# A change to a kernel

A Trainium2 kernel in raw Bass. Each change is traced through the code before it is run; then its result is given, and at the end why.

## The inputs

From the reference program:

~~~python
kernel_name = 'mk_gnn_resnorm_d4_gnn_r8_561e7b'
~~~

The reference program's inputs, by name, type and shape:

~~~text
x: float32 [12500, 16]
src: int32 [412500]
dst: int32 [412500]
edge_attr_16: float32 [412500, 16]
edge_type_8: int32 [412500]
L0_gnn_edge_emb: float32 [8, 256]
L0_gnn_w_ih: float32 [48, 16]
L0_gnn_w_hh: float32 [48, 16]
L0_gnn_b_ih: float32 [48]
L0_gnn_b_hh: float32 [48]
L1_gnn_We: float32 [16, 256]
L1_gnn_be: float32 [256]
L1_gnn_bias: float32 [16]
L2_gnn_W1: float32 [8, 16, 16]
L2_gnn_root1: float32 [16, 16]
L2_gnn_b1: float32 [16]
L2_gnn_W2: float32 [8, 16, 16]
L2_gnn_root2: float32 [16, 16]
L2_gnn_b2: float32 [16]
L3_gnn_W1: float32 [64, 32]
L3_gnn_b1: float32 [64]
L3_gnn_W2: float32 [16, 64]
L3_gnn_b2: float32 [16]
~~~

## The kernel

This version passes the check below. Parts that the changes do not touch are left out, as marked.

~~~python
from contextlib import ExitStack, contextmanager
import concourse.bass as bass
import concourse.mybir as mybir
import numpy as np
F32, I32, BF16 = mybir.dt.float32, mybir.dt.int32, mybir.dt.bfloat16
F16, F8, I16 = mybir.dt.float16, mybir.dt.float8e4, mybir.dt.int16
ALU = mybir.AluOpType
ACT = mybir.ActivationFunctionType
AX = mybir.AxisListType
P = 128
N_NODES = 12500
N_EDGES = 412500
D = 16
TYPES = 8
# ... lines 15 to 24 left out
Q = 4
QUADS = -(-BLOCKS // Q)
C = 5
SPARE = 3
SECOND = 32
STEPS = 7
CT = STEPS * C
ROUNDS = CT
PER_CHUNK = 1873
ATTR_TILES = TILES
GROUP = 320
GROUPS = N_NODES // GROUP
SELF = GROUPS
NT = GROUPS + 1
BATCH = 10
BATCHES = NT // BATCH
# ... lines 41 to 46 stand in the diff
ST_KIND = ST_SEL + NT * P
ST_CODE = ST_KIND + NT * 8
ST_SELT = ST_CODE + NT * 4
ST_BYTES = ST_SELT + NT * P
NOWHERE = 1000000.0
ATTR_SHARE = 18
SORT_SHARE = 15
# ... lines 54 to 57 left out
AW = D + 1
# ... lines 59 to 61 left out
EVEN = "the count is even, and the loop goes by twos"
assert all(n * PER_CHUNK >> 16 == n // CT for n in range(TILES + CT)) and (TILES + CT) * PER_CHUNK < 1 << 24
# ... lines 64 to 68 left out
    sb = lambda name, shape, dt=F32: ctx.enter_context(nc.sbuf_tensor(name, shape, dt))
# ... lines 70 to 78 left out
    m.upper_b = sb("upper_b", [P, P], BF16)
    m.ones_b = sb("ones_b", [P, P], BF16)
# ... lines 81 to 83 left out
    m.first = sb("first", [P, BLOCKS])
# ... lines 85 to 91 left out
    m.last = sb("last", [1, BLOCKS], I32)
# ... lines 93 to 112 left out
    sb = lambda name, shape, dt=F32: ctx.enter_context(nc.sbuf_tensor(name, shape, dt))
# ... lines 114 to 131 left out
def load_and_constants(nc, m, e, a, tables, rec, spills):
    with ExitStack() as ctx:
        sb = lambda name, shape, dt=F32: ctx.enter_context(nc.sbuf_tensor(name, shape, dt))
# ... lines 135 to 137 left out
        row = [sb(f"row{n}", [P, P]) for n in range(3)]
# ... lines 139 to 154 left out
        need = sb("need", [1, QUADS, Q])
# ... lines 156 to 172 left out
        with nc.Block() as block:
            @block.sync
            def _(sp):
# ... lines 176 to 187 left out
                whole = (BLOCKS - 1) * P
                sp.dma_start(m.x[:, 0:BLOCKS - 1, 0:D],
                             a["x"][0:whole, :].rearrange("(b p) f -> p b f", p=P)).then_inc(x_in, 16)
                sp.dma_start(m.x[0:LAST_NODES, BLOCKS - 1, 0:D], a["x"][whole:N_NODES, :]).then_inc(x_in, 16)
# ... lines 192 to 195 left out
                for r in rec:
                    sp.dma_start(r[0:SLOTS, :].rearrange("(b p j) f -> p b (j f)", p=P, j=NT),
                                 wide_zero[:, :].unsqueeze(1).to_broadcast([P, QUADS, NT * RW])).then_inc(zeroed, 16)
                    n += 1
                for spill in spills:
                    w = spill.shape[1]
                    sp.dma_start(spill.rearrange("(b p) f -> p b f", p=P),
                                 wide_zero[:, 0:w].unsqueeze(1).to_broadcast([P, BLOCKS + 1, w])).then_inc(zeroed, 16)
# ... lines 204 to 206 left out
            def small_loads():
# ... lines 208 to 236 left out
                for p in range(3):
                    for side in range(2):
                        at = (3 * side + p) * (D + 1)
                        for n in range(2):
                            part = (n + side) % 2
# ... lines 242 to 305 left out
            def _(dve):
                v = nc.vector
                count = [0]
                def link(ins):
                    count[0] += 1
                    ins.then_inc(dve_step, 1)
                    dve.wait_ge(dve_step, count[0])
# ... lines 313 to 345 left out
                v.tensor_reduce(ends[:, 1, :], has2[:, :, :], AX.X, ALU.max).then_inc(ends_ready, 1)
# ... lines 347 to 412 left out
                link(v.tensor_scalar(e.key[:, :], ia, float(P * NT), None, ALU.mult))
                link(v.tensor_tensor(e.key[:, :], e.key[:, :], fa[:, :], ALU.add))
                link(v.tensor_scalar(fa[:, :], e.fields[:, :, 1], float(N_NODES), NOWHERE, ALU.is_ge, ALU.mult))
                link(v.tensor_tensor(e.key[:, :], e.key[:, :], fa[:, :], ALU.add))
                link(v.tensor_copy(m.ident_h[:, :], m.ident[:, :]))
                link(v.tensor_copy(m.upper_b[:, :], m.upper[:, :]))
                v.memset(m.ones_b[:, :], 1.0)
def sort_pass(nc, m, e, attr, rec, lines, stream, tail):
    with ExitStack() as ctx:
        sb = lambda n, shape, dt=F32: ctx.enter_context(nc.sbuf_tensor(f"sort_{n}", shape, dt))
# ... lines 423 to 442 stand in the diff
        cols = sb("cols", [P, 2, 2, 3, NT], F16)
        square = sb("square", [P, 2, NT])
        cols_t = sb("cols_t", [3 * NT, 2, P], F16)
        rows_all = sb("rows", [SECOND + 3, NT, 2, P], F16)
        rows = [rows_all[at:at + 3, :, :, :] for at in (0, SECOND)]
# ... lines 448 to 453 left out
        spill_i = sb("spill_i", [1, Q], I32)
        spill_sum = [sb(f"spill_sum{k}", [1, Q]) for k in range(2)]
        zero_rec = sb("zero_rec", [P, RW])
        ends_room = m.own48.rearrange("p b k f -> p (b k f)").bitcast(F8)
        sources = sb("sources", [P, 2, 2, SORT_SHARE], BF16)
        lo1 = [ends_room[:, h * SORT_SHARE * P:(h + 1) * SORT_SHARE * P].rearrange("p (t n) -> p t n", n=P) for h in range(2)]
# ... lines 460 to 486 stand in the diff
                "sources_taken", "ends_made", "ends_summed", "hist_done", "rows_done"))
        landed = [m.dma_sem(f"sort_landed{k}") for k in range(2)]
# ... lines 489 to 495 stand in the diff
        SEL_T = SPREAD * ROW_GROUPS
        GROUPS_ALL = SEL_T + ROW_GROUPS
        MIDDLE = SPREAD * P // 2
        def quad_end(eng, n):
            return eng.value_load(m.quad_chunks[0:1, bass.ds(n + 1, 1)], min_val=1, max_val=1 << 14)
        def quad_range(eng, n):
            i0 = eng.value_load(m.quad_chunks[0:1, bass.ds(n, 1)], min_val=0, max_val=1 << 14)
            i1 = eng.value_load(m.quad_chunks[0:1, bass.ds(n + 1, 1)], min_val=1, max_val=1 << 14)
            return i0, i1
# ... lines 505 to 507 left out
        def chunk_tiles(t0, i, i0):
            local = nc.s_assert_within(i - i0, 0, TILES // CT, skip_runtime_bounds_check_because=BOUNDED) & LOCAL
            at = nc.s_assert_within(t0 + local * CT, 0, TILES - CT, skip_runtime_bounds_check_because=BOUNDED)
            return bass.ds(at, CT)
        def side_of(i):
            return bass.ds(i & 1, 1)
        def hots(h):
            return made[:, h, :].bitcast(F8)
        def tiles_of(n):
            w, first = n // ROW_GROUPS, WIDE * (n % ROW_GROUPS)
# ... lines 518 to 520 left out
        with nc.Block() as block:
            @block.sync
            def _(sp):
                def quad_of(n):
                    i0, i1 = quad_range(sp, n)
                    return i0, i1, first_tiles(sp, n)
                def load_attrs(quad):
                    i0, i1, t0 = quad
                    with sp.Fori(i0, i1) as i:
                        sp.wait_ge(attr_in, i * (16 * Q))
                        sp.sem_inc(sp_passed, 1)
                        sp.wait_ge(scattered, i + 1)
# ... lines 533 to 562 left out
                def move_blocks(n, blocks):
                    i1 = quad_end(sp, n)
                    sp.wait_ge(scattered, i1 + 2)
# ... lines 566 to 579 left out
                with sp.Fori(0, QUADS - 2) as n:
                    ahead = quad_of(n + 2)
                    move_blocks(n, Q)
                    load_attrs(ahead)
# ... lines 584 to 586 left out
                for q in range(Q):
                    n = sp.value_load(m.spill[0:1, Q + 1 + q:Q + 2 + q], min_val=0, max_val=TILES * P)
                    at = nc.s_assert_within(n + SLOTS, 0, TRASH, skip_runtime_bounds_check_because=BOUNDED)
                    sp.dma_start(rec[q][bass.ds(at, P), :], zero_rec[:, :]).then_inc(wiped, 16)
                sp.wait_ge(wiped, 16 * Q)
                sp.wait_ge(stored, (BLOCKS + 2) * 32)
            @block.gpsimd
            def _(pool):
# ... lines 595 to 617 stand in the diff
                    scatter(1, u * 2 + 1, u * (ROUNDS * 16 * Q), False)
                    scatter(0, u * 2 + 2, u * (ROUNDS * 16 * Q) + ROUNDS * 16 * Q, False)
                for k in range(2):
                    pool.wait_ge(landed[k], pairs * (ROUNDS * 16 * Q) + (ROUNDS + 1 - k >> 1) * (16 * Q))
                    pool.sem_inc(passed, 1)
                pool.sem_inc(scattered, 1)
            @block.scalar
            def _(act):
                act.sem_inc(scattered, 2)
                act.wait_ge(ring_made, READY)
                ones = m.iota[:, 1:2].unsqueeze(1).to_broadcast([P, Q, CT])
                def quad_of(n):
                    i0, i1 = quad_range(act, n)
                    return i0, i1, first_tiles(act, n)
                def fill(quad):
                    i0, i1, t0 = quad
                    with act.Fori(i0, i1) as i:
# ... lines 635 to 640 left out
                        last.then_inc(fields_ready, 1)
# ... lines 642 to 645 left out
                def take_rows(b, h):
                    act.wait_ge(stored, b * 32 + 32)
                    act.sem_inc(act_passed, 1)
                    now = hots(h)
                    by_window = now[:, 0:GROUPS * SPREAD * P].rearrange("p (j k n) -> p j k n", k=SPREAD, n=P)
                    for n in range(GROUPS_ALL):
                        w, first, count = tiles_of(n)
# ... lines 653 to 665 left out
                def take_blocks(first, blocks):
                    take_cols(first)
                    for q in range(blocks):
                        if q + 1 < blocks:
                            take_cols(first + q + 1)
                        take_rows(first + q, q & 1)
                for n in range(2):
                    fill(quad_of(n))
                with act.Fori(0, QUADS - 2) as n:
                    ahead = quad_of(n + 2)
                    take_blocks(n * Q, Q)
                    fill(ahead)
                take_blocks((QUADS - 2) * Q, Q)
                take_blocks((QUADS - 1) * Q, BLOCKS - (QUADS - 1) * Q)
# ... lines 680 to 713 stand in the diff
                    for what in range(2):
                        last = mm(ps_cols[:, what, :], cols[:, h, what, :, :].rearrange("p r j -> p (r j)"), m.ident_h[:, :],
                                  start=True, stop=True, skip_group_check=True)
                    last.then_inc(cols_turned, 1)
                def spread(b, h, turns):
                    pe.wait_ge(rows_in[h], turns * 16 + 16)
                    pe.sem_inc(pe_passed, 1)
                    for n in range(GROUPS_ALL):
                        w, first, count = tiles_of(n)
# ... lines 723 to 725 left out
                        for k in range(0, count, 4):
                            end = min(count, k + 4)
                            last = mm(row_bank(n)[:, k:end, :], windows[h][:, w, :], rows[h][:, first + k:first + end, what, :],
# ... lines 729 to 759 left out
                    spread(b, b & 1, b >> 1)
                    count_sources(b, b & 1)
                    end_rows()
                mm(hist, m.zeros[:, 0:P], m.zeros[:, 0:BLOCKS], start=False, stop=True, skip_group_check=True)\
                    .then_inc(hist_done, 1)
# ... lines 765 to 772 stand in the diff
                for c in range(C):
                    spare = SPARE - 1 if c == C - 1 else c & 1
                    v.tensor_scalar(trash[:, :, c], m.trash_row[:, :].to_broadcast([P, Q]), float(spare * P), None,
                                    ALU.add).then_inc(ring_made, 1)
                v.tensor_scalar(row_first[:, :], m.first[:, 0:QUADS], float(NT), None, ALU.mult).then_inc(ring_made, 1)
                for q in range(Q):
                    v.tensor_scalar(key_bias[:, :, q], m.minus_first[:, 0:QUADS], 3.0 * NT, -float(q * P * NT), ALU.mult, ALU.add)\
# ... lines 780 to 790 left out
                for h, at in enumerate((0, SECOND)):
# ... lines 792 to 797 left out
                                         m.ident[at:at + 3, at + 1:at + 2], ALU.add))
                    link(v.tensor_tensor(line_at[:, 0:SPREAD + 1], line_at[:, 0:SPREAD + 1],
                                         line_at[:, SPREAD + 1:SPREAD + 2].to_broadcast([3, SPREAD + 1]), ALU.subtract))
                    for w in range(SPREAD + 1):
                        link(v.tensor_scalar(windows[h][:, w, :], m.iota[at:at + 3, :], line_at[:, SPREAD + 2:SPREAD + 3],
# ... lines 803 to 823 stand in the diff
                        ins.then_inc(step, 1)
# ... lines 825 to 898 stand in the diff
                    dve.sem_inc(dve_passed, 1)
                    for k, (out, w) in enumerate(((hi1, BLOCKS), (lo1, P))):
                        shape = [P, SORT_SHARE, w]
                        last = v.tensor_tensor(out[h], sources[:, h, k, :].unsqueeze(2).to_broadcast(shape),
                                               m.iota[:, 0:w].unsqueeze(1).to_broadcast(shape), ALU.is_equal, saturate=False)
                    last.then_inc(ends_made, 1)
                def columns(b, h):
# ... lines 906 to 908 left out
                    v.tensor_scalar(x[:, 0, :], recb[:, h, :, D + 1:D + 2].squeeze(2), -float(MIDDLE), None, ALU.add)
# ... lines 910 to 915 left out
                    v.tensor_tensor(cols[:, h, :, 1, :], square[:, :, :], cols[:, h, :, 0, :], ALU.subtract).then_inc(codes_made, 1)
                def build(b, h):
                    now = hots(h)
                    mine = bass.ds(b * SORT_SHARE + ATTR_SHARE * BLOCKS, SORT_SHARE)
                    v.tensor_copy(sources[:, h, 0, :], m.src_hi[:, mine])
                    v.tensor_copy(sources[:, h, 1, :], m.src_lo[:, mine]).then_inc(sources_taken, 1)
# ... lines 922 to 969 left out
def spill_pass(nc, m, name, rec, table, sums, wide, by_attr):
    cols = wide * D + (0 if by_attr else TYPES)
    with ExitStack() as ctx:
        sb = lambda n, shape, dt=F32: ctx.enter_context(nc.sbuf_tensor(f"{name}_{n}", shape, dt))
# ... lines 974 to 982 left out
        place = sb("place", [P, 1])
# ... lines 984 to 987 left out
        src_ready, turned, same_made, outer_made, sums_ready, place_made, out_ready, step, passed = (
            sem(n) for n in ("src_ready", "turned", "same_made", "outer_made", "sums_ready", "place_made", "out_ready",
                             "step", "passed"))
        rec_in, landed, added = (m.dma_sem(f"{name}_{n}") for n in ("rec_in", "landed", "added"))
        def count(eng):
            return [0] + [eng.value_load(m.spill[0:1, q:q + 1], min_val=1, max_val=TILES * Q) for q in range(1, Q + 1)]
        def total(eng):
            return eng.value_load(m.spill[0:1, Q:Q + 1], min_val=1, max_val=TILES * Q)
        with nc.Block() as block:
            @block.sync
            def _(sp):
                n = count(sp)
                for q in range(Q):
                    with sp.Fori(n[q], n[q + 1]) as i:
                        sp.wait_ge(out_ready, i + 1)
                        sp.sem_inc(passed, 1)
                        at = nc.s_assert_within((i - n[q]) * P + SLOTS, 0, TRASH, skip_runtime_bounds_check_because=BOUNDED)
                        sp.dma_start(recs[:, :], rec[q][bass.ds(at, P), :]).then_inc(rec_in, 16)
            @block.gpsimd
            def _(pool):
                n = total(pool)
                with pool.Fori(0, n) as i:
                    pool.wait_ge(src_ready, i + 1)
                    pool.sem_inc(passed, 1)
                    nc.gpsimd.indirect_dma_start(
                        out=xg[:, :], out_offset=None, in_=table,
                        in_offset=bass.IndirectOffsetOnAxis(ap=src[:, 0:1], axis=0)).then_inc(landed, 16)
                    pool.wait_ge(out_ready, i + 2)
                    pool.wait_ge(added, i * 16)
                    pool.sem_inc(passed, 1)
                    nc.gpsimd.indirect_dma_start(
                        out=sums, out_offset=bass.IndirectOffsetOnAxis(ap=out_idx[:, 0:1], axis=0),
                        in_=out_rows[:, :], in_offset=None, compute_op=ALU.add).then_inc(added, 16)
# ... lines 1021 to 1041 left out
            def _(dve):
# ... lines 1043 to 1046 left out
                with dve.Fori(0, n) as i:
                    dve.wait_ge(rec_in, i * 16 + 16)
                    v.tensor_copy(src[:, :], recs[:, D + 4:D + 5]).then_inc(src_ready, 1)
                    if not by_attr:
                        v.tensor_scalar(outer[:, cols - TYPES:cols], m.iota[:, 1:1 + TYPES], recs[:, D + 3:D + 4], None,
                                        ALU.is_equal).then_inc(step, 1)
# ... lines 1053 to 1064 left out
                    v.tensor_tensor(place[:, :], recs[:, D + 2:D + 3], place[:, :], ALU.add).then_inc(place_made, 1)
                    dve.wait_ge(landed, i * 16 + 16)
                    kinds = recs[:, 0:AW] if by_attr else outer[:, cols - TYPES:cols]
                    v.tensor_tensor(outer[:, 0:wide * D].rearrange("p (w f) -> p w f", f=D),
                                    kinds.unsqueeze(2).to_broadcast([P, wide, D]),
                                    xg[:, :].unsqueeze(1).to_broadcast([P, wide, D]), ALU.mult).then_inc(outer_made, 1)
def kind_pass(nc, m, name, stream, spilled, layer, by_count=None, count=False, weights=(), width=D):
# ... lines 1072 to 1074 left out
    with ExitStack() as ctx:
        sb = lambda n, shape, dt=F32: ctx.enter_context(nc.sbuf_tensor(f"{name}_{n}", shape, dt))
# ... lines 1077 to 1079 left out
        hot = [sb(f"hot{q}", [P, chunks_in[q] * P // 2], BF16) for q in range(BATCHES)]
# ... lines 1081 to 1097 left out
        (gathered, taken, expanded, added, finished, own_made, own_turned, turned_out, multiplied,
         step, passed, rows_ready, pe_passed, dve_passed, act_passed) = (
            sem(n) for n in ("gathered", "taken", "expanded", "added", "finished", "own_made", "own_turned", "turned_out",
# ... lines 1101 to 1104 left out
        with nc.Block() as block:
            @block.sync
            def _(sp):
                def load_hot(b, q):
                    at, n = q * BATCH * SPREAD * P // 2, chunks_in[q] * P // 2
                    sp.dma_start(hot[q][:, :], stream[bass.ds(b, 1), :, at:at + n].squeeze(0)).then_inc(hot_in[q], 16)
# ... lines 1111 to 1118 left out
                def next_block(b, b2, h):
                    for q in range(BATCHES):
                        sp.wait_ge(gathered, b * BATCHES + q + 1)
                        sp.sem_inc(passed, 1)
                        load_hot(b2, q)
                        sp.wait_ge(expanded, b * BATCHES + q + 3)
                        sp.sem_inc(passed, 1)
                        load_kind(b2, q)
                        sp.wait_ge(added, b * BATCHES + q + 3)
                        sp.sem_inc(passed, 1)
                        load_sel(b2, q)
                        if q == 0 and h is not None:
                            sp.wait_ge(finished, b + 2)
                            sp.sem_inc(passed, 1)
# ... lines 1133 to 1150 left out
            def _(pe):
                mm = nc.tensor.matmul
                def gather(b, q, h):
                    now = hots(hot[q])
                    pe.wait_ge(taken, b * BATCHES + q + 1)
# ... lines 1156 to 1168 left out
                def scatter(b, q, h):
                    now = hots(sel[q])
# ... lines 1171 to 1191 left out
                pe.sem_inc(taken, 2)
# ... lines 1193 to 1210 left out
            def _(act):
                def take(b, q, h):
# ... lines 1213 to 1218 left out
                    nc.scalar.copy(feats[q & 1][:, :, :, :].rearrange("p j k f -> p (j k f)"), got[q & 1][:, 0:BATCH * 3 * D])\
                        .then_inc(taken, 1)
# ... lines 1221 to 1245 left out
            def _(dve):
                v = nc.vector
                def expand(b, q, h):
                    kinds = hots(kind[q]).rearrange("p (j t) -> p j t", t=TYPES)
                    shape = [P, BATCH, TYPES, 3, D]
                    dve.wait_ge(taken, b * BATCHES + q + 3)
# ... lines 1252 to 1255 left out
                    v.tensor_tensor(full[q & 1][:, :, 0:cols].rearrange("p j (t k f) -> p j t k f", t=TYPES, k=3),
                                    feats[q & 1][:, :, :, :].unsqueeze(2).to_broadcast(shape),
                                    masks[q & 1][:, :, :, :].unsqueeze(3).to_broadcast(shape), ALU.mult).then_inc(expanded, 1)
# ... lines 1259 to 1290 left out
def attr_pass(nc, m, name, stream, rec, spilled, weights):
# ... lines 1292 to 1294 left out
    with ExitStack() as ctx:
        sb = lambda n, shape, dt=F32: ctx.enter_context(nc.sbuf_tensor(f"{name}_{n}", shape, dt))
# ... lines 1297 to 1308 left out
        away = sb("away", [P, share, BLOCKS + P], BF16)
# ... lines 1310 to 1318 left out
        (gathered, taken, expanded, added, finished, own_made, own_turned, turned_out, multiplied, lo_made, passed,
         rows_ready, pe_passed, hist_made, hist_summed, src_taken, pool_passed, away_made) = (
            sem(n) for n in ("gathered", "taken", "expanded", "added", "finished", "own_made", "own_turned", "turned_out",
# ... lines 1322 to 1326 left out
        with nc.Block() as block:
            @block.sync
            def _(sp):
# ... lines 1330 to 1339 left out
                with nc.Fori(0, QUADS - 1, engines=[sp.engine], hint_back_edge=True) as n:
                    b = n * Q
                    for k in range(Q):
                        sp.wait_ge(added, (b + k) * BATCHES + BATCHES + 2)
                        sp.sem_inc(passed, 1)
                        load(n + (k + 2) // Q, (k + 2) % Q)
                        sp.wait_ge(finished, b + k + 3)
                        sp.sem_inc(passed, 1)
# ... lines 1348 to 1351 left out
            def _(pool):
                g = nc.gpsimd
                with nc.Fori(0, BLOCKS, 2, engines=[pool.engine], hint_back_edge=True) as pair:
                    b = nc.s_assert_within(pair, 0, BLOCKS - 2, skip_runtime_bounds_check_because=EVEN)
                    for h in range(2):
                        now = bass.ds((b + h) * share + first_tile, share)
                        pool.wait_ge(hist_made, b + h + 1)
                        g.tensor_copy(src_hi[:, h, :], m.src_hi[:, now]).then_inc(src_taken, 1)
                        g.tensor_copy(src_lo[:, h, :], m.src_lo[:, now]).then_inc(src_taken, 1)
            @block.tensor
            def _(pe):
                mm = nc.tensor.matmul
                def histogram(b, h):
                    pe.wait_ge(hist_made, b + 3)
                    for n in range(share):
                        last = mm(hist[:, :], ends1[h][:, n, BLOCKS:], ends1[h][:, n, 0:BLOCKS], start=False, stop=False,
                                  skip_group_check=True)
                    last.then_inc(hist_summed, 1)
                def gather(b, q, h):
                    now = hots(h)
                    pe.wait_ge(taken, b * BATCHES + q + 1)
# ... lines 1373 to 1425 left out
                mm(hist[:, :], m.zeros[:, 0:P], m.zeros[:, 0:BLOCKS], start=False, stop=True,
                   skip_group_check=True).then_inc(multiplied, 1)
            @block.scalar
            def _(act):
                def source_hots(b, h):
# ... lines 1431 to 1437 left out
                    nc.scalar.activation(ends1[h][:, :, :], away[:, :, :], ACT.Relu, bias=m.iota[:, 1:2], scale=-1.0).then_inc(hist_made, 1)
# ... lines 1439 to 1459 left out
            def _(dve):
# ... lines 1461 to 1464 left out
                def expand(b, q, h):
                    js = slice(q * BATCH, (q + 1) * BATCH)
                    shape = [P, BATCH, AW, D]
                    dve.wait_ge(gathered, b * BATCHES + q + 1)
                    dve.wait_ge(added, b * BATCHES + q + 1)
                    v.tensor_reduce(feats[q & 1][:, :, :], got[q & 1][:, 0:BATCH * 3 * D].rearrange("p (j k f) -> p j f k", k=3, f=D),
                                    AX.X, ALU.add).then_inc(taken, 1)
# ... lines 1472 to 1503 left out
def split_pass(nc, m, name, first=False):
# ... lines 1505 to 1507 left out
        step = sem("step")
# ... lines 1509 to 1523 left out
def node_pass(nc, m, name, body, table_out=None):
    with ExitStack() as ctx:
        sb = lambda n, shape, dt=F32: ctx.enter_context(nc.sbuf_tensor(f"{name}_{n}", shape, dt))
# ... lines 1527 to 1529 left out
        step, to_act, from_act, x_ready = (sem(n) for n in ("step", "to_act", "from_act", "x_ready"))
        x_out = m.dma_sem(f"{name}_x_out")
        asked = []
        with nc.Block() as block:
            @block.vector
            def _(dve):
                v = nc.vector
                count = [0]
# ... lines 1538 to 1569 left out
def relu_pass(nc, m, table_out):
    h_ready, h_out = m.dma_sem("h_ready"), m.dma_sem("h_out")
    with nc.sbuf_tensor("h_keep", [P, BLOCKS, D], F32) as keep, nc.Block() as block:
# ... lines 1573 to 1586 left out
        step, to_act, from_act = (sem(n) for n in ("step", "to_act", "from_act"))
# ... lines 1588 to 1612 left out
def spill_sheaf_pass(nc, m, rec, table, sums):
    with ExitStack() as ctx:
        sb = lambda n, shape, dt=F32: ctx.enter_context(nc.sbuf_tensor(f"x4_{n}", shape, dt))
# ... lines 1616 to 1619 left out
        idx = sb("idx", [P, 2], I32)
# ... lines 1621 to 1632 left out
        part = sb("part", [P, 2, D])
# ... lines 1634 to 1636 left out
        place = sb("place", [P, 2])
# ... lines 1638 to 1644 left out
        ones_made, ids_ready, idx_ready, turned, x_ready, hid_in_psum, hid_ready, v_ready, same_made, msg_made, sums_ready, \
            place_made, out_ready, step, passed = (
                sem(n) for n in ("ones_made", "ids_ready", "idx_ready", "turned", "x_ready", "hid_in_psum", "hid_ready", "v_ready",
                                 "same_made", "msg_made", "sums_ready", "place_made", "out_ready", "step", "passed"))
        rec_in, landed, added = (m.dma_sem(f"x4_{n}") for n in ("rec_in", "landed", "added"))
        LINKS = 17
        def total(eng):
            return eng.value_load(m.spill[0:1, Q:Q + 1], min_val=1, max_val=TILES * Q)
        with nc.Block() as block:
# ... lines 1654 to 1663 left out
            def _(pool):
                n = total(pool)
                with nc.Fori(0, n, engines=[pool.engine], hint_back_edge=True) as i:
                    pool.wait_ge(idx_ready, i + 1)
                    pool.sem_inc(passed, 1)
                    for k in range(2):
                        nc.gpsimd.indirect_dma_start(
                            out=xg[:, k, :], out_offset=None, in_=table,
                            in_offset=bass.IndirectOffsetOnAxis(ap=idx[:, k:k + 1], axis=0)).then_inc(landed, 16)
# ... lines 1673 to 1681 left out
            def _(pe):
                mm, tr = nc.tensor.matmul, nc.tensor.transpose
# ... lines 1684 to 1717 left out
            def _(dve):
# ... lines 1719 to 1722 left out
                with nc.Fori(0, n, engines=[dve.engine], hint_back_edge=True) as i:
                    done = [0]
# ... lines 1725 to 1767 left out
def slot_sheaf_pass(nc, m, stream, tail):
    K3 = 3 * (D + 1)
    BT = 8
    NB = NT // BT
    SUB = 4
    NS = NT // SUB
    SET = (0, 1, 2, 0, 1)
    with ExitStack() as ctx:
        sb = lambda n, shape, dt=F32: ctx.enter_context(nc.sbuf_tensor(f"sheaf_{n}", shape, dt))
# ... lines 1777 to 1784 left out
        side = [sb(f"side{w}", [P, 3 * K3], BF16) for w in range(2)]
# ... lines 1786 to 1805 left out
        part = sb("part", [P, BT, 2, D])
# ... lines 1807 to 1825 left out
        LINKS = 10
# ... lines 1827 to 1833 left out
        with nc.Block() as block:
# ... lines 1835 to 1948 left out
            def _(pe):
                mm = nc.tensor.matmul
# ... lines 1951 to 2116 left out
                    def need(number):
                        dve.wait_ge(step, n * LINKS + number + 3)
# ... lines 2119 to 2174 left out
        part = [ctx.enter_context(nc.sbuf_tensor(f"part{k}", [P, BLOCKS, D], F32)) for k in range(2)]
# ... lines 2176 to 2234 left out
def gnn_kernel(nc, a, out):
    dram = lambda name, shape, dt=F32: nc.dram_tensor(name, shape, dt, kind="Internal").ap()
# ... lines 2237 to 2239 left out
    rec = [dram(f"rec{q}", (TRASH + SPARE * P, RW)) for q in range(Q)]
# ... lines 2241 to 2296 left out
~~~

## The check

Each version is built for the chip and then run in the instruction-level simulator with its race detector on. The run must end, and the outputs must be finite and agree with the reference within bounds. A version can fail by a data race, a semaphore race, a deadlock, NaN or inf, wrong values, a read of memory that it has not written, or a refusal by the build. The simulator fills memory that was never written with NaN and refuses most reads of bytes that still belong to an earlier tile. The race detector takes semaphore waits and drains, with what follows from them, as order. Queue order serves between TensorE's matmuls and transposes, except in the row-tile case below; on another engine it does not order a compute instruction's write after an earlier compute instruction's read, whatever the distance. It also counts as data races, when nothing orders them, two engines on one PSUM bank and 32-partition quadrant, reads included; two matmuls from different row tiles of one tiling mode into one bank and quadrant; and two Pool instructions in which different Q7 cores both read or both write the same 16 partitions, the cores being counted from each operand's start partition. A wait on an engine's compute instruction covers its earlier compute instructions. Most reads of SBUF or PSUM bytes last written under another tensor's name are refused, padding included.

## Change 1, to the kernel above

~~~diff
--- before.py
+++ after.py
@@ -41,6 +41,7 @@
 SPREAD = 3
 HOTS = GROUPS * SPREAD + 1
 SLOTS = QUADS * P * NT
+FAR = 32
 TRASH = SLOTS + TILES * P
 RW = D + 5
 ST_SEL = HOTS * P
@@ -423,20 +424,20 @@
         pb = lambda n, shape: ctx.enter_context(nc.psum_tensor(f"sort_{n}", shape, F32))
         sem = ctx.enter_context(stage_semaphores(nc, "sort"))
         ring = sb("ring", [P, 2, Q, CT, RW])
-        idx = sb("idx", [P, 2, STEPS, Q, C], I32)
+        idx = sb("idx", [P, 2, Q, CT], I32)
         keys = sb("keys", [P, Q, CT])
         key_bias = sb("key_bias", [P, QUADS, Q])
-        hot_all = sb("hot", [P, 2, 2, Q // 2 * (C + 1) * NT], BF16)
-        hots_of = hot_all.rearrange("p a w (q c g) -> p a w q c g", q=Q // 2, c=C + 1)
+        hots_of = sb("hot", [P, Q, CT, NT], BF16)
+        own_sum = sb("own_sum", [P, Q, NT], BF16)
         row_first = sb("row_first", [P, QUADS])
         row = sb("row", [P, NT])
         base = sb("base", [P, Q, NT])
-        before = sb("before", [P, Q, C, NT])
-        rank, off, inside, here, slot, away, part, whole, over = (
-            sb(n, [P, Q, C]) for n in ("rank", "off", "inside", "here", "slot", "away", "part", "whole", "over"))
-        late_wide = sb("late", [P, Q * (C + 1)], BF16)
-        late_of = late_wide.rearrange("p (q c) -> p q c", q=Q)
-        late = late_of[:, :, 0:C]
+        before = [sb(f"before{k}", [P, Q, C, NT]) for k in range(2)]
+        rank, off, inside, here, slot = (sb(n, [P, Q, CT]) for n in ("rank", "off", "inside", "here", "slot"))
+        late_wide, ahead_a, ahead_b = (sb(n, [P, Q, FAR + CT], BF16) for n in ("late", "ahead_a", "ahead_b"))
+        late = late_wide[:, :, FAR:]
+        late_sum = sb("late_sum", [P, Q], BF16)
+        over_base = sb("over_base", [P, Q])
         late_base = sb("late_base", [P, Q])
         trash = sb("trash", [P, Q, C])
         recb = sb("recb", [P, 2, NT, RW])
@@ -460,27 +461,22 @@
         hi_at = 2 * SORT_SHARE * P
         hi1 = [ends_room[:, hi_at + h * SORT_SHARE * BLOCKS:hi_at + (h + 1) * SORT_SHARE * BLOCKS]
                .rearrange("p (t n) -> p t n", n=BLOCKS) for h in range(2)]
-        HALF = Q // 2
         ps_count = pb("ps_count", [P, 2, 2, 512])
-        ps_sums = ps_count[:, :, :, 0:HALF * (C + 1) * NT].rearrange("p a w (q c g) -> p a w q c g", q=HALF, c=C + 1)
-        ps_before = ps_sums[:, :, :, :, 0:C, :]
-        ps_total = ps_sums[:, :, :, :, C, :]
+        ps_before, ps_total = (ps_count[:, 0, w, 0:Q * NT] for w in range(2))
         ps_late_all = pb("ps_late", [P, 512])
         ps_cols = ps_late_all[0:3 * NT, P:3 * P].rearrange("p (w n) -> p w n", w=2)
-        ps_late_sums = ps_late_all[:, 0:Q * (C + 1)].rearrange("p (q c) -> p q c", q=Q)
-        ps_late = ps_late_sums[:, :, 0:C]
-        ps_late_total = ps_late_sums[:, :, C]
+        ps_late, ps_late_total = (ps_late_all[:, w * Q:(w + 1) * Q] for w in range(2))
         ps_rows = pb("ps_rows", [P, 2, 4, P])
         ps_hist = pb("ps_hist", [P, 512])
         hist = ps_hist[:, 0:BLOCKS]
         row_banks = [ps_rows.rearrange("p w k n -> p (w k) n")]
         row_banks += [ps_count[:, a, :, :].rearrange("p w (k n) -> p (w k) n", n=P) for a in range(2)]
-        (keys_ready, fields_ready, idx_ready, scattered, hot_made, counted, taken, late_made, late_counted, step,
+        (keys_ready, fields_ready, idx_ready, scattered, hot_made, counted, late_made, late_counted, step,
          rows_ready, rows_taken, codes_made, built, passed, sp_passed, base_made, ring_made, spill_made,
          dve_passed, pe_passed, act_passed, x_made, squares_made, kinds_made, cols_turned, cols_taken, line_made,
          sources_taken, ends_made, ends_summed, hist_done, rows_done) = (
             sem(n) for n in (
-                "keys_ready", "fields_ready", "idx_ready", "scattered", "hot_made", "counted", "taken", "late_made",
+                "keys_ready", "fields_ready", "idx_ready", "scattered", "hot_made", "counted", "late_made",
                 "late_counted", "step", "rows_ready", "rows_taken", "codes_made", "built", "passed", "sp_passed",
                 "base_made", "ring_made", "spill_made", "dve_passed", "pe_passed",
                 "act_passed", "x_made", "squares_made", "kinds_made", "cols_turned", "cols_taken", "line_made",
@@ -489,7 +485,6 @@
         attr_in, rec_in, lines_out, stored, wiped = (
             m.dma_sem(f"sort_{n}") for n in ("attr_in", "rec_in", "lines_out", "stored", "wiped"))
         rows_in = [m.dma_sem(f"sort_rows_in{h}") for h in range(2)]
-        LINKS = 14
         READY = 5 + C + Q
         WIDE = 8
         ROW_GROUPS = NT // WIDE
@@ -595,23 +590,21 @@
                 def scatter(side, chunk, rounds, first):
                     pool.wait_ge(fields_ready, chunk + 1)
                     pool.sem_inc(passed, 1)
-                    for s in range(STEPS):
-                        pool.wait_ge(idx_ready, chunk * STEPS + (s + 1))
-                        pool.sem_inc(passed, 1)
-                        for c in range(C):
-                            at = s * C + c
-                            set_of = (at + side) & 1
-                            before_it = rounds + (at + side * ROUNDS >> 1) * (16 * Q)
-                            if not first or at > 1:
-                                pool.wait_ge(landed[set_of], before_it)
-                                if at == 1:
-                                    pool.sem_inc(scattered, 1)
-                                else:
-                                    pool.sem_inc(passed, 1)
-                            for q in range(Q):
-                                nc.gpsimd.indirect_dma_start(
-                                    out=rec[q], out_offset=bass.IndirectOffsetOnAxis(ap=idx[:, side, s, q, c:c + 1], axis=0),
-                                    in_=ring[:, side, q, at, :], in_offset=None).then_inc(landed[set_of], 16)
+                    pool.wait_ge(idx_ready, chunk + 1)
+                    pool.sem_inc(passed, 1)
+                    for at in range(CT):
+                        set_of = (at + side) & 1
+                        before_it = rounds + (at + side * ROUNDS >> 1) * (16 * Q)
+                        if not first or at > 1:
+                            pool.wait_ge(landed[set_of], before_it)
+                            if at == 1:
+                                pool.sem_inc(scattered, 1)
+                            else:
+                                pool.sem_inc(passed, 1)
+                        for q in range(Q):
+                            nc.gpsimd.indirect_dma_start(
+                                out=rec[q], out_offset=bass.IndirectOffsetOnAxis(ap=idx[:, side, q, at:at + 1], axis=0),
+                                in_=ring[:, side, q, at, :], in_offset=None).then_inc(landed[set_of], 16)
                 pairs = pool.value_load(m.quad_chunks[0:1, QUADS + 1:QUADS + 2], min_val=1, max_val=1 << 13)
                 scatter(0, 0, 0, True)
                 with pool.Fori(0, pairs) as u:
@@ -680,34 +673,21 @@
             @block.tensor
             def _(pe):
                 mm = nc.tensor.matmul
-                def count(a, s):
-                    now = slice(s & 1, (s & 1) + 1)
-                    pe.wait_ge(hot_made, a + (s + 1))
-                    pe.wait_ge(taken, a + (s + 1 if s else 2))
-                    for w in range(2):
-                        mm(ps_count[:, now, w, 0:HALF * (C + 1) * NT].squeeze(1), m.upper_b[:, :],
-                           hot_all[:, now, w, :].squeeze(1), start=True, stop=False, skip_group_check=True)
-                        for d in range(1, C + 1):
-                            last = mm(ps_sums[:, now, w, :, d:C + 1, :].squeeze(1), m.ones_b[:, :],
-                                      hots_of[:, now, w, :, 0:C + 1 - d, :].squeeze(1), start=False, stop=d == C,
-                                      skip_group_check=True)
-                    last.then_inc(counted, 1)
-                def count_late(a, s):
-                    pe.wait_ge(late_made, a + (s + 1))
-                    mm(ps_late_all[:, 0:Q * (C + 1)], m.upper_b[:, :], late_wide[:, :], start=True, stop=False, skip_group_check=True)
-                    for d in range(1, C + 1):
-                        last = mm(ps_late_sums[:, :, d:C + 1], m.ones_b[:, :], late_of[:, :, 0:C + 1 - d], start=False,
-                                  stop=d == C, skip_group_check=True)
-                    last.then_inc(late_counted, 1)
+                def count(i):
+                    pe.wait_ge(hot_made, i + 1)
+                    mm(ps_before, m.upper_b[:, :], own_sum.rearrange("p q g -> p (q g)"), start=True, stop=True)
+                    mm(ps_total, m.ones_b[:, :], own_sum.rearrange("p q g -> p (q g)"), start=True, stop=True)\
+                        .then_inc(counted, 1)
+                def count_late(i):
+                    pe.wait_ge(late_made, i + 1)
+                    mm(ps_late, m.upper_b[:, :], late_sum[:, :], start=True, stop=True, skip_group_check=True)
+                    mm(ps_late_total, m.ones_b[:, :], late_sum[:, :], start=True, stop=True, skip_group_check=True)\
+                        .then_inc(late_counted, 1)
                 def one_quad(n, b):
                     i0, i1 = quad_range(pe, n)
                     with pe.Fori(i0, i1) as i:
-                        a = i * STEPS
-                        count(a, 0)
-                        for s in range(STEPS):
-                            if s + 1 < STEPS:
-                                count(a, s + 1)
-                            count_late(a, s)
+                        count(i)
+                        count_late(i)
                 def turn_cols(b, h):
                     pe.wait_ge(codes_made, b + 1)
                     pe.wait_ge(cols_taken, b)
@@ -765,8 +745,8 @@
             @block.vector
             def _(dve):
                 v = nc.vector
-                v.memset(hot_all[:, :, :, :], 0.0)
-                v.memset(late_wide[:, :], 0.0)
+                for ahead in (late_wide, ahead_a, ahead_b):
+                    v.memset(ahead[:, :, :], 0.0)
                 v.memset(ring[:, :, :, :, :], 1.0).then_inc(ring_made, 1)
                 v.memset(late_base[:, :], float(SLOTS)).then_inc(ring_made, 1)
                 v.memset(zero_rec[:, :], 0.0).then_inc(ring_made, 1)
@@ -803,21 +783,8 @@
                                              line_at[:, w:w + 1], ALU.mult, ALU.add))
                 dve.sem_inc(ring_made, 1)
                 dve.wait_ge(ring_made, READY)
-                dve.sem_inc(counted, 2)
-                dve.sem_inc(taken, 2)
                 dve.sem_inc(built, 2)
-                def my_keys_of(s):
-                    return keys[:, :, s * C:(s + 1) * C]
-                def find(a, s):
-                    now = slice(s & 1, (s & 1) + 1)
-                    dve.wait_ge(counted, a + (s + 1))
-                    shape = [P, Q, C, NT]
-                    v.tensor_tensor(hots_of[:, now, :, :, 0:C, :].squeeze(1).rearrange("p w q c g -> p (w q) c g"),
-                                    my_keys_of(s).unsqueeze(3).to_broadcast(shape),
-                                    row[:, :].unsqueeze(1).unsqueeze(1).to_broadcast(shape), ALU.is_equal).then_inc(hot_made, 1)
-                def place(i, a, s):
-                    now = slice(s & 1, (s & 1) + 1)
-                    my_keys = my_keys_of(s)
+                def place(i):
                     done = [0]
                     def made_one(ins):
                         done[0] += 1
@@ -825,74 +792,95 @@
                         return done[0]
                     def need(number):
                         dve.wait_ge(step, number)
-                    dve.wait_ge(counted, a + (s + 3))
-                    halves = lambda x: x.rearrange("p (w q) c g -> p w q c g", w=2)
-                    for w in range(2):
-                        n_before = made_one(v.tensor_tensor(
-                            halves(before[:, :, :, :])[:, w, :, :, :], ps_before[:, now, w, :, :, :].squeeze(1),
-                            base[:, w * HALF:(w + 1) * HALF, :].unsqueeze(2).to_broadcast([P, HALF, C, NT]), ALU.add))
-                    n_off = made_one(v.tensor_scalar(off[:, :, :], my_keys, row[:, 0:1], None, ALU.subtract))
-                    need(n_before)
-                    v.tensor_tensor(base[:, :, :].rearrange("p (w q) g -> p w q g", w=2),
-                                    base[:, :, :].rearrange("p (w q) g -> p w q g", w=2),
-                                    ps_total[:, now, :, :, :].squeeze(1), ALU.add).then_inc(taken, 1)
-                    n_mine = made_one(v.tensor_tensor(before[:, :, :, :], before[:, :, :, :],
-                                                      hots_of[:, now, :, :, 0:C, :].squeeze(1)
-                                                      .rearrange("p w q c g -> p (w q) c g"), ALU.mult))
+                    shape = [P, Q, C, NT]
+                    for s in range(STEPS):
+                        mine = slice(s * C, (s + 1) * C)
+                        last = v.tensor_tensor(hots_of[:, :, mine, :], keys[:, :, mine].unsqueeze(3).to_broadcast(shape),
+                                               row[:, :].unsqueeze(1).unsqueeze(1).to_broadcast(shape), ALU.is_equal)
+                    n_hots = made_one(last)
+                    need(n_hots)
+                    v.tensor_reduce(own_sum[:, :, :], hots_of.rearrange("p q c g -> p q g c"), AX.X, ALU.add)\
+                        .then_inc(hot_made, 1)
+                    n_off = made_one(v.tensor_scalar(off[:, :, :], keys[:, :, :], row[:, 0:1], None, ALU.subtract))
                     need(n_off)
                     n_inside = made_one(v.tensor_scalar(inside[:, :, :], off[:, :, :], 0.0, None, ALU.is_ge))
-                    need(n_mine)
-                    n_rank = made_one(v.tensor_reduce(rank[:, :, :], before[:, :, :, :], AX.X, ALU.add))
                     need(n_inside)
                     n_here = made_one(v.scalar_tensor_tensor(here[:, :, :], off[:, :, :], float(NT), inside[:, :, :],
                                                              ALU.is_lt, ALU.mult))
+                    dve.wait_ge(counted, i + 1)
+                    by_stream = lambda x: x.rearrange("p (q g) -> p q g", q=Q)
+                    n_first = made_one(v.tensor_tensor(before[0][:, :, 0, :], by_stream(ps_before), base[:, :, :], ALU.add))
+                    v.tensor_tensor(base[:, :, :], base[:, :, :], by_stream(ps_total), ALU.add)
+                    for s in range(STEPS):
+                        now = before[s & 1]
+                        for c in range(C - 1):
+                            need(n_first)
+                            n_first = made_one(v.tensor_tensor(now[:, :, c + 1, :], now[:, :, c, :],
+                                                               hots_of[:, :, s * C + c, :], ALU.add))
+                        need(n_first)
+                        if s + 1 < STEPS:
+                            n_first = made_one(v.tensor_tensor(before[s + 1 & 1][:, :, 0, :], now[:, :, C - 1, :],
+                                                               hots_of[:, :, s * C + C - 1, :], ALU.add))
+                        mine = slice(s * C, (s + 1) * C)
+                        n_mine = made_one(v.tensor_tensor(now[:, :, :, :], now[:, :, :, :], hots_of[:, :, mine, :], ALU.mult))
+                        need(n_mine)
+                        n_rank = made_one(v.tensor_reduce(rank[:, :, mine], now[:, :, :, :], AX.X, ALU.add))
                     need(n_rank)
-                    v.tensor_scalar(late[:, :, :], rank[:, :, :], float(P), None, ALU.is_ge).then_inc(late_made, 1)
-                    n_slot = made_one(v.scalar_tensor_tensor(slot[:, :, :], rank[:, :, :], float(NT), my_keys, ALU.mult, ALU.add))
+                    n_late = made_one(v.tensor_scalar(late, rank[:, :, :], float(P), None, ALU.is_ge))
+                    n_slot = made_one(v.scalar_tensor_tensor(slot[:, :, :], rank[:, :, :], float(NT), keys[:, :, :],
+                                                             ALU.mult, ALU.add))
+                    need(n_late)
+                    v.tensor_reduce(late_sum[:, :], late, AX.X, ALU.add).then_inc(late_made, 1)
+                    n_ahead = made_one(v.tensor_tensor(ahead_a[:, :, FAR:], late_wide[:, :, FAR - 1:FAR - 1 + CT],
+                                                       late_wide[:, :, FAR - 2:FAR - 2 + CT], ALU.add))
+                    sides, far = (ahead_a, ahead_b), 2
+                    while far <= FAR:
+                        need(n_ahead)
+                        n_ahead = made_one(v.tensor_tensor(sides[1][:, :, FAR:], sides[0][:, :, FAR:],
+                                                           sides[0][:, :, FAR - far:FAR - far + CT], ALU.add))
+                        sides, far = sides[::-1], 2 * far
                     need(n_slot)
-                    need(n_here)
-                    n_away = made_one(v.tensor_tensor(away[:, :, :], slot[:, :, :], trash[:, :, :], ALU.subtract))
+                    wide_trash = trash[:, :, :].unsqueeze(2).to_broadcast([P, Q, STEPS, C])
+                    by_step = lambda x: x[:, :, :].rearrange("p q (s c) -> p q s c", c=C)
+                    n_away = made_one(v.tensor_tensor(by_step(off), by_step(slot), wide_trash, ALU.subtract))
                     need(n_away)
-                    n_part = made_one(v.tensor_tensor(part[:, :, :], away[:, :, :], here[:, :, :], ALU.mult))
+                    n_part = made_one(v.tensor_tensor(inside[:, :, :], off[:, :, :], here[:, :, :], ALU.mult))
                     need(n_part)
-                    n_whole = made_one(v.tensor_tensor(whole[:, :, :], part[:, :, :], trash[:, :, :], ALU.add))
-                    dve.wait_ge(late_counted, a + (s + 1))
-                    n_over = made_one(v.tensor_tensor(over[:, :, :], ps_late,
-                                                      late_base[:, :].unsqueeze(2).to_broadcast([P, Q, C]), ALU.add))
+                    n_whole = made_one(v.tensor_tensor(by_step(off), by_step(inside), wide_trash, ALU.add))
+                    dve.wait_ge(late_counted, i + 1)
+                    n_base = made_one(v.tensor_tensor(over_base[:, :], ps_late, late_base[:, :], ALU.add))
+                    need(n_base)
+                    v.tensor_tensor(late_base[:, :], late_base[:, :], ps_late_total, ALU.add)
+                    need(n_ahead)
+                    n_over = made_one(v.tensor_tensor(rank[:, :, :], sides[0][:, :, FAR:],
+                                                      over_base[:, :].unsqueeze(2).to_broadcast([P, Q, CT]), ALU.add))
                     need(n_over)
-                    n_over = made_one(v.tensor_tensor(over[:, :, :], over[:, :, :], slot[:, :, :], ALU.subtract))
-                    v.tensor_tensor(late_base[:, :], late_base[:, :], ps_late_total, ALU.add)
+                    n_over = made_one(v.tensor_tensor(here[:, :, :], rank[:, :, :], slot[:, :, :], ALU.subtract))
                     need(n_over)
-                    n_over = made_one(v.tensor_tensor(over[:, :, :], over[:, :, :], late[:, :, :], ALU.mult))
+                    n_over = made_one(v.tensor_tensor(rank[:, :, :], here[:, :, :], late, ALU.mult))
                     need(n_over)
                     need(n_whole)
-                    dve.sem_inc(step, -LINKS)
-                    v.tensor_tensor(idx[:, side_of(i), s, :, :].squeeze(1), whole[:, :, :], over[:, :, :], ALU.add)\
+                    dve.wait_ge(scattered, i + 1)
+                    dve.sem_inc(step, -done[0])
+                    v.tensor_tensor(idx[:, side_of(i), :, :].squeeze(1), off[:, :, :], rank[:, :, :], ALU.add)\
                         .then_inc(idx_ready, 1)
-                    assert done[0] == LINKS, done
                 def one_quad(n):
                     i0, i1 = quad_range(dve, n)
                     t0 = first_tiles(dve, n)
-                    dve.wait_ge(idx_ready, i0 * STEPS)
+                    dve.wait_ge(idx_ready, i0)
                     v.memset(base[:, :, :], 0.0)
                     v.tensor_scalar(row[:, :], m.iota[:, 0:NT], row_first[:, bass.ds(n, 1)], None, ALU.add)\
                         .then_inc(base_made, 1)
                     dve.wait_ge(base_made, n + 1)
                     dve.sem_inc(dve_passed, 1)
                     with dve.Fori(i0, i1) as i:
-                        a = i * STEPS
                         for q in range(Q):
                             last = v.tensor_scalar(keys[:, q, :], e.key[:, chunk_tiles(t0[q], i, i0)],
                                                    key_bias[:, bass.ds(n, 1), q:q + 1].squeeze(1), None, ALU.add)
                         last.then_inc(keys_ready, 1)
-                        dve.wait_ge(scattered, i + 1)
+                        dve.wait_ge(keys_ready, i + 1)
                         dve.sem_inc(dve_passed, 1)
-                        dve.wait_ge(keys_ready, i + 1)
-                        find(a, 0)
-                        for s in range(STEPS):
-                            if s + 1 < STEPS:
-                                find(a, s + 1)
-                            place(i, a, s)
+                        place(i)
                 def split_sources(b, h):
                     dve.wait_ge(sources_taken, b + 1)
                     dve.wait_ge(ends_summed, b + 1)
~~~

### Trace

1. Hunks in order.
 - Constants: `FAR = 32`.
 - Buffers: `idx` becomes [P,2,Q,CT]; `hots_of` becomes a full-chunk BF16 tensor. `own_sum`, two `before` buffers, `late_wide`/`ahead_a`/`ahead_b`, `late_sum` and `over_base` appear. `away`, `part`, `whole`, `over` go.
 - PSUM: `ps_before`/`ps_total` are the first 160 columns of two `ps_count` banks; `ps_late`/`ps_late_total` are columns 0:4 and 4:8 of `ps_late_all`.
 - Semaphores: `taken` and `LINKS` are removed.
 - Pool: one `idx_ready` wait per chunk.
 - PE: two matmuls per count.
 - DVE: memsets, `place(i)` rewritten, `find` removed, the `scattered` wait moved.

2. Sizes. N_NODES // GROUP = 39, so NT = 40, CT = 35, Q = 4, C = 5. `hots_of` is 4·35·40·2 = 11200 B against 3840 before; `own_sum` is 320; `before` is 6400 against 3200. The [P,Q,CT] set is 5·560 = 2800 against 720. The three wide rows are 3·4·67·2 = 1608 against 48. Growth is near 14.5 KB. Other allocations are left out, so no total can be formed.

3. Counting. Are ranks still unique? The matmul with `upper_b` counts lower partitions over all 35 columns, and the `before` chain adds earlier columns of the same partition. Together with `base` each member gets one rank. `own_sum` is at most 35, exact in BF16. The order differs from the old column-major one but is still a permutation. Each matmul writes 160 columns, inside its own bank, with `start=True`.

4. BF16 output of an add `tensor_reduce`. Is it refused as low-precision accumulation? Whether an allowance surrounds the kernel is in left-out lines. The Trainium skill does not say whether the builder checks this, so the verdict does not rest on it.

5. Late prefix. `ahead_a[j] = late[j-1] + late[j-2]`; far = 2, 4, 8, 16, 32 gives windows 4, 8, 16, 32, 64. The smallest slice start is FAR-32 = 0, inside the memset padding. Five swaps leave `sides[0]` at `ahead_b`, which holds the final sums. Each step has `need(n_ahead)`, so the ping-pong never overwrites an unfinished read.

6. Pool handshake. DVE chunk 2 waits `scattered` ≥ 3. ACT gives 2, and chunk 1's `at == 1` gives the third after the chunk 0 `landed` waits. Chunk 1's `idx_ready` (2) precedes that DVE wait, so there is no cycle. The write to `idx[side 0]` for chunk 2 comes after chunk 0's transfers landed. Pool waits `idx_ready` ≥ chunk+1, one increment per chunk. At a quad start, `idx_ready` ≥ i0 matches.

7. PE against DVE without `taken`. Count(i+1) waits `hot_made` ≥ i+2. That increment sits on a DVE reduce after `need(n_hots)` of the next chunk, well after DVE finished reading `ps_total` of chunk i. DVE rewrites `own_sum` only after it waited `counted` for the previous chunk. `late_made` likewise follows the earlier `ps_late_total` read. The row-bank handoff between quads lies partly in omitted lines.

8. `step` total: 1 hots, 3 off/inside/here, 1 first, 28 chain, 6 next-first, 7 mine, 7 rank = 53. Then late, slot and ahead bring 56; five doublings 61; away, part, whole 64; base 65; three over 68. `need(n_over)` waits for 68 before `dve.sem_inc(step, -done[0])`. All increments have arrived, so the reset is ordered.

9. Read-then-write pairs on DVE. Old code: `n_before` read `base`, then `need(n_before)`, then the `base` update. New code, after `dve.wait_ge(counted, i + 1)`: `n_first = made_one(v.tensor_tensor(before[0][:, :, 0, :], by_stream(ps_before), base[:, :, :], ALU.add))`, directly followed by `v.tensor_tensor(base[:, :, :], base[:, :, :], by_stream(ps_total), ALU.add)`. Is there a wait between? For chunk 0, `n_first` has number 5. The only prior waits are `need(3)` at most and `counted`. The first `need(n_first)` stands inside the loop, after the `base` write is issued. Both instructions touch the same 640 bytes of `base`, a read then a write. The check does not take DVE queue order for a write after an earlier read, so nothing orders this pair.

10. Does the matching late update close the same way? There, `need(n_base)` stands between the read of `late_base` and its rewrite, so that pair is ordered. The `base` pair lacks this line.

11. Second spot, s = 0: after `need(n_first)` (number 9), number 10 reads `now[:, :, C - 1, :]` into `before[1]`. Number 11, `n_mine`, then writes all of `now`, slot C-1 included. No `need(10)` stands between. The same happens for s = 1..5; s = 6 skips the add and is clean.

12. Remaining reuse. `off` is rewritten by `n_away` after waits past its readers (numbers 3 and 4). `inside` is rewritten after number 4 is covered. `here` is rewritten after `need(n_part)`. `rank` is rewritten after `need(n_late)` and `need(n_slot)`. `before[1]` at s = 1 writes `before[0]` slot 0 only after a chain wait that covers the s = 0 rank reduce. `keys` is rewritten after `need(n_slot)`. These hold.

13. Weighing. The arithmetic, handshake and reset hold. The unordered `base` pair is met on every schedule, in the first chunk's `place`, before the second pair on `before`. Data could well be right, but by the check's text queue order does not order this write after the read. A builder refusal over BF16 reduces or space remains possible but unsupported. The forecast is a data race on `base`.

Verdict before the run: it fails with a data race (chance of passing: 10 in 100).

### Result

The version was refused by the build.

~~~text
ValueError: Not accumulating in float32! This might be a precision bug. Fix or silence `with nc.allow_low_precision(reason=...):`
  line 745, in sort_pass: @block.vector
  line 925, in _: one_quad(0)
  line 883, in one_quad: place(i)
  line 802, in place: v.tensor_reduce(own_sum[:, :, :], hots_of.rearrange("p q c g -> p q g c"), AX.X, ALU.add)\
~~~

## Trying a fix

The build refuses line 802: a `tensor_reduce` with `ALU.add` whose output `own_sum` is BF16, so it is not accumulated in float32. Change 1 adds this line, and its reduce into BF16 `late_sum` is the same slip. The integer sums of at most 35 are exact, but the rule asks for a float32 output, while the matmuls take BF16. Each sum therefore needs a float32 reduce, a wait, then a copy to BF16. `before[1][:, :, 0, :]` and `over_base` are float32, have the right shapes and are idle there, so no allocation grows. Steps 9 and 11 also found two reads overwritten without a wait, of `base` and of slot C-1 of `now`; each gets `need(n_first)` between the two instructions.

~~~diff
--- before.py
+++ after.py
@@ -800,6 +800,8 @@
                     n_hots = made_one(last)
                     need(n_hots)
-                    v.tensor_reduce(own_sum[:, :, :], hots_of.rearrange("p q c g -> p q g c"), AX.X, ALU.add)\
-                        .then_inc(hot_made, 1)
+                    n_own = made_one(v.tensor_reduce(before[1][:, :, 0, :], hots_of.rearrange("p q c g -> p q g c"),
+                                                     AX.X, ALU.add))
+                    need(n_own)
+                    v.tensor_copy(own_sum[:, :, :], before[1][:, :, 0, :]).then_inc(hot_made, 1)
                     n_off = made_one(v.tensor_scalar(off[:, :, :], keys[:, :, :], row[:, 0:1], None, ALU.subtract))
                     need(n_off)
@@ -811,4 +813,5 @@
                     by_stream = lambda x: x.rearrange("p (q g) -> p q g", q=Q)
                     n_first = made_one(v.tensor_tensor(before[0][:, :, 0, :], by_stream(ps_before), base[:, :, :], ALU.add))
+                    need(n_first)
                     v.tensor_tensor(base[:, :, :], base[:, :, :], by_stream(ps_total), ALU.add)
                     for s in range(STEPS):
@@ -822,4 +825,5 @@
                             n_first = made_one(v.tensor_tensor(before[s + 1 & 1][:, :, 0, :], now[:, :, C - 1, :],
                                                                hots_of[:, :, s * C + C - 1, :], ALU.add))
+                            need(n_first)
                         mine = slice(s * C, (s + 1) * C)
                         n_mine = made_one(v.tensor_tensor(now[:, :, :, :], now[:, :, :, :], hots_of[:, :, mine, :], ALU.mult))
@@ -831,5 +835,7 @@
                                                              ALU.mult, ALU.add))
                     need(n_late)
-                    v.tensor_reduce(late_sum[:, :], late, AX.X, ALU.add).then_inc(late_made, 1)
+                    n_sum = made_one(v.tensor_reduce(over_base[:, :], late, AX.X, ALU.add))
+                    need(n_sum)
+                    v.tensor_copy(late_sum[:, :], over_base[:, :]).then_inc(late_made, 1)
                     n_ahead = made_one(v.tensor_tensor(ahead_a[:, :, FAR:], late_wide[:, :, FAR - 1:FAR - 1 + CT],
                                                        late_wide[:, :, FAR - 2:FAR - 2 + CT], ALU.add))
~~~

Both reduces now end in float32, and the copies keep BF16 for the matmuls. The scratch bytes are rewritten only after the waits for `counted` and `late_counted`, which follow the copies. `done[0]` grows from 68 to 70, and the reset follows it. The two added waits order the `base` and `before` pairs. Open risks are the SBUF total, the bank handoff in left-out lines and the missing `skip_group_check` on the count matmuls; a pass is somewhat more likely than not. Chance of passing: 66 in 100.

The patched version passed the check.

The run confirms that float32 reduces followed by BF16 copies clear the refusal, which cures it; the patched version was not run on a chip. The fix's "needs" for the float32 reduce is too strict: the message also offers `nc.allow_low_precision(reason=...)`, which exact sums of at most 35 could justify. Both `need(n_first)` rest on the check's text, by which queue order on the Vector engine does not order a write after an earlier read.

## Why change 1 failed

The rule comes from the message; the check's text names a refusal by the build without listing its rules. Before the change the counts were formed in PSUM, created with `F32`, by matmuls, and `rank`, the output of the printed add-reduce in `place`, was F32 by default. The values were never at risk: the Vector engine computes in FP32 internally by the Trainium skill's VectorE page, and BF16 holds every whole number up to 256.

The trace in hindsight. Step 4 met the exact place and let it go: it supposed that an allowance might surround the kernel, and did not name `late_sum`. The printed lines of `sort_pass` in the passing code showed no BF16 add-reduce that an outer allowance would have had to serve. Step 13 then ranked a race first, though a refusal comes before any simulation.

Step 9 called the read of `base` by `n_first` and the following write of `base` a race, and step 13 made that the forecast. The build stopped before anything ran, and the patched version has a wait there, so no printed run bears the race out. Step 11's pair on `now[:, :, C - 1, :]` is in the same position: the patched version puts `need(n_first)` before `n_mine`, and the pair never ran without it. The count of 68 in step 8, which the two new numbered reduces make 70, and the exactness of 35 in step 3 hold.

To carry over. When a change adds a `tensor_reduce` with `ALU.add`, check its output's dtype. Where a matmul needs the sum in BF16, either reduce into a float32 tensor, wait, and copy to BF16, or state the reason in `nc.allow_low_precision(reason=...)`, as the message offers. Where the result must be exact, prove separately that every sum that can occur is exact in BF16, as whole numbers up to 256 are.
